# One more step of pipeline lag between the first and second edge layers, with the hidden ring, the drain into the tail and the SBUF budget adapted

A Trainium2 kernel in raw Bass, reviewed for correctness before it was run.

## The reference

~~~python
import numpy as np
import jax
import jax.numpy as jnp
def _softmax(x, axis=-1):
    return jax.nn.softmax(x, axis=axis)
def _gelu(x):
    return jax.nn.gelu(x, approximate=True)
def _silu(x):
    return jax.nn.silu(x)
def _sigmoid(x):
    return jax.nn.sigmoid(x)
def _layernorm(x, axis=-1, eps=1e-05):
    m = jnp.mean(x, axis=axis, keepdims=True)
    v = jnp.var(x, axis=axis, keepdims=True)
    return (x - m) / jnp.sqrt(v + eps)
def _scatter_add(tgt, idx, src, axis=0):
    return tgt.at[idx].add(src)
def _segment_sum(src, seg, n):
    return jax.ops.segment_sum(src, seg, n)
kernel_name = 'mk_gnn_resnorm_d1_gnn_r8_0426aa'
def setup_inputs(seed: int=0):
    np.random.seed(seed)
    _w = jnp.asarray
    def _rec_inputs():
        import jax
        import jax.numpy as jnp
        _gk = jax.random.key(seed)
        x = -0.0009044 + 1 * jax.random.normal(jax.random.fold_in(_gk, 1), (12500, 64), jnp.float32)
        src = jax.random.randint(jax.random.fold_in(_gk, 2), (200000,), 0, 12500, jnp.int32)
        dst = jnp.minimum((12500 * jax.random.uniform(jax.random.fold_in(_gk, 3), (200000,)) ** 2.0).astype(jnp.int32), 99999)
        _o = jnp.argsort(dst, stable=True)
        src = src[_o]
        dst = dst[_o]
        edge_attr_64 = 0.000189758 + 1.00013 * jax.random.normal(jax.random.fold_in(_gk, 11), (200000, 64), jnp.float32)
        edge_weight1 = jax.random.uniform(jax.random.fold_in(_gk, 13), (200000, 1), jnp.float32, 0.0, 4.99999)
        return (x, src, dst, edge_attr_64, edge_weight1)
    x, src, dst, edge_attr_64, edge_weight1 = _rec_inputs()
    def _L0_gnn_setup():
        import jax, jax.numpy as jnp
        import numpy as np
        N_NODES = 3125
        N_EDGES = 100000
        NODE = 64
        EDGE = 64
        CUTOFF = 5.0
        def ssp(x):
            return jax.nn.softplus(x) - jnp.log(2.0)
        key = jax.random.key(seed)
        ks = jax.random.split(key, 12)
        s = 0.1
        return {'node_state': jax.random.normal(ks[0], (N_NODES, NODE), dtype=jnp.float32), 'edges': jax.random.randint(ks[1], (N_EDGES, 2), 0, N_NODES, dtype=jnp.int64 if jax.config.jax_enable_x64 else jnp.int32), 'edge_state': jax.random.normal(ks[2], (N_EDGES, EDGE), dtype=jnp.float32), 'edges_distance': jax.random.uniform(ks[3], (N_EDGES, 1), dtype=jnp.float32) * CUTOFF, 'We1': jax.random.normal(ks[4], (EDGE, NODE), dtype=jnp.float32) * s, 'be1': jnp.zeros((NODE,), dtype=jnp.float32), 'We2': jax.random.normal(ks[5], (NODE, NODE), dtype=jnp.float32) * s, 'be2': jnp.zeros((NODE,), dtype=jnp.float32), 'Wn1': jax.random.normal(ks[6], (2 * NODE, 2 * NODE), dtype=jnp.float32) * s, 'bn1': jnp.zeros((2 * NODE,), dtype=jnp.float32), 'Wn2': jax.random.normal(ks[7], (2 * NODE, NODE), dtype=jnp.float32) * s, 'bn2': jnp.zeros((NODE,), dtype=jnp.float32), 'Ws1': jax.random.normal(ks[8], (NODE, NODE), dtype=jnp.float32) * s, 'bs1': jnp.zeros((NODE,), dtype=jnp.float32), 'Ws2': jax.random.normal(ks[9], (NODE, NODE), dtype=jnp.float32) * s, 'bs2': jnp.zeros((NODE,), dtype=jnp.float32)}
    _L0_gnn_all = _L0_gnn_setup()
    _L0_gnn_in = {k: v for k, v in _L0_gnn_all.items() if k in ('We1', 'be1', 'We2', 'be2', 'Wn1', 'bn1', 'Wn2', 'bn2', 'Ws1', 'bs1', 'Ws2', 'bs2')}
    del _L0_gnn_all
    return {'x': x, 'src': src, 'dst': dst, 'edge_attr_64': edge_attr_64, 'edge_weight1': edge_weight1, 'L0_gnn_We1': _L0_gnn_in['We1'], 'L0_gnn_be1': _L0_gnn_in['be1'], 'L0_gnn_We2': _L0_gnn_in['We2'], 'L0_gnn_be2': _L0_gnn_in['be2'], 'L0_gnn_Wn1': _L0_gnn_in['Wn1'], 'L0_gnn_bn1': _L0_gnn_in['bn1'], 'L0_gnn_Wn2': _L0_gnn_in['Wn2'], 'L0_gnn_bn2': _L0_gnn_in['bn2'], 'L0_gnn_Ws1': _L0_gnn_in['Ws1'], 'L0_gnn_bs1': _L0_gnn_in['bs1'], 'L0_gnn_Ws2': _L0_gnn_in['Ws2'], 'L0_gnn_bs2': _L0_gnn_in['bs2']}
def reference(x, src, dst, edge_attr_64, edge_weight1, L0_gnn_We1, L0_gnn_be1, L0_gnn_We2, L0_gnn_be2, L0_gnn_Wn1, L0_gnn_bn1, L0_gnn_Wn2, L0_gnn_bn2, L0_gnn_Ws1, L0_gnn_bs1, L0_gnn_Ws2, L0_gnn_bs2):
    import jax
    import jax.numpy as jnp
    def _L0_gnn_ref(node_state, edges, edge_state, edges_distance, We1, be1, We2, be2, Wn1, bn1, Wn2, bn2, Ws1, bs1, Ws2, bs2):
        import jax, jax.numpy as jnp
        import numpy as np
        N_NODES = 3125
        N_EDGES = 100000
        NODE = 64
        EDGE = 64
        CUTOFF = 5.0
        def ssp(x):
            return jax.nn.softplus(x) - jnp.log(2.0)
        num_edges = edges.shape[0]
        nodes = node_state[edges].reshape(num_edges, -1)
        gates = ssp(edge_state @ We1 + be1) @ We2 + be2
        soft_cutoff = 1.0 - jax.nn.sigmoid(5.0 * (edges_distance - (CUTOFF - 1.5)))
        gates = gates * soft_cutoff
        h = ssp(nodes @ Wn1 + bn1) @ Wn2 + bn2
        messages = h * gates
        message_sum = jnp.zeros_like(node_state).at[edges[:, 1]].add(messages)
        new_state = node_state + (ssp(message_sum @ Ws1 + bs1) @ Ws2 + bs2)
        return new_state
    edge_index_t = jnp.stack([src, dst], axis=1)
    x = _layernorm(x + _L0_gnn_ref(x, edge_index_t, edge_attr_64, edge_weight1, L0_gnn_We1, L0_gnn_be1, L0_gnn_We2, L0_gnn_be2, L0_gnn_Wn1, L0_gnn_bn1, L0_gnn_Wn2, L0_gnn_bn2, L0_gnn_Ws1, L0_gnn_bs1, L0_gnn_Ws2, L0_gnn_bs2), axis=-1)
    return x
_drawn_inputs = setup_inputs
def setup_inputs(seed=0):
    import zlib
    import numpy as np
    out = dict(_drawn_inputs(seed))
    spreads = {'L0_gnn_be1': (0.0, 0.1),
     'L0_gnn_be2': (0.0, 0.1),
     'L0_gnn_bn1': (0.0, 0.402),
     'L0_gnn_bn2': (0.0, 0.1),
     'L0_gnn_bs1': (0.0, 0.367),
     'L0_gnn_bs2': (0.0, 0.1)}
    factors = {}
    for name, (base, spread) in spreads.items():
        noise = np.random.default_rng([zlib.crc32(name.encode()), seed]).standard_normal(out[name].shape)
        drawn = base * np.exp(spread * noise) if base else spread * noise
        out[name] = jnp.asarray(drawn.astype(out[name].dtype))
    for name, factor in factors.items():
        out[name] = (out[name] * factor).astype(out[name].dtype)
    return out
~~~

## The kernel before

This version passed the check below.

Parts that the change does not touch are left out, as marked.

~~~python
from contextlib import ExitStack
import numpy as np
import concourse.bass as bass
from concourse import mybir
from concourse.alu_op_type import AluOpType as ALU
F32 = mybir.dt.float32
BF16 = mybir.dt.bfloat16
I32 = mybir.dt.int32
U8 = mybir.dt.uint8
ACT = mybir.ActivationFunctionType
AX_X = mybir.AxisListType.X
LN2 = float(np.log(2.0))
P = 128
PAIR = 2 * P
QUAD = 2 * PAIR
HALF = 64
W = 46
RING = 4
ARING = 16
EPS = 1e-5
SHARES = 2
SOON = 2
BRING = 8
ROWS0 = 80
ROWS_EVERY = 24
ROWS_N = 13
ROWS_BEFORE = 30
ROWS_TURN = (12, 8, 12, 12, 8, 12, 12, 8, 12, 12, 8, 12)
HAND = 8
ROWS_FIRST = tuple(sum(ROWS_TURN[:n]) for n in range(len(ROWS_TURN)))
IN_RANGE = "windows' places are the least of N - W and of destinations, which are nodes"
IN_X = "sources are nodes"
def reached(i, n):
    return not isinstance(i, int) or i >= n
def steps(eng, first, last, peel, unroll, body, tail=0):
# ... lines 36 to 50 left out
def gnn_layer(nc, x, src, dst, edge_attr, dist, We1, be1, We2, be2, Wn1, bn1, Wn2, bn2,
              Ws1, bs1, Ws2, bs2, out):
    N, D = x.shape
    E = src.shape[0]
    F = 2 * D
    assert D == 64 and F == P and N > P
    PB = 125
    GN = 4 * PB
    NG = N // GN
    NB = 4 * NG
    assert NG * GN == N
    X_GROUPS = [0, 2, 6, 10, 14, 18, 22, NG]
    NS = len(X_GROUPS) - 1
    X_STEP = {4 * X_GROUPS[n] - 16: n for n in range(2, NS)}
    SB = -(-N // P)
    SB += SB % 2
    NQ = -(-E // QUAD)
    FULL = E // QUAD
    REM = E - FULL * QUAD
    REMP = REM - PAIR
    assert FULL == NQ - 1 and REMP > 0 and PAIR % REMP == 0 and REMP % 64 == 0
    NT = 4 * NQ
    RG = -(-NQ // P)
    RL = NQ - (RG - 1) * P
    assert RG > 1 and RL > 1
    ROW_QUADS = [ROWS0 + ROWS_EVERY * i for i in range(ROWS_N)]
    assert sum(ROWS_TURN) == P and all(n % 4 == 0 for n in ROWS_TURN) and 2 * len(ROWS_TURN) == ROWS_EVERY
    assert ROWS0 % HAND == 0 and ROWS_EVERY % HAND == 0 and ROWS0 >= ROWS_EVERY and ROW_QUADS[-1] < NQ - 4
    STEPS = 8
    NODE0 = 206
    BACK = 4
    EARLY = NG - 3
    TAIL0 = NODE0 + STEPS * EARLY
    assert NODE0 % 2 == 0 and EARLY % 2 == 0 and TAIL0 + STEPS < NQ < TAIL0 + STEPS + 3
    SHARE0 = 4
    SHARE1 = SHARE0 + 4 * (NG - SHARES)
    LATE = 16
    assert SHARES == 2 and SHARE0 % 4 == 0 and SHARE1 % ARING == 0 and SHARE1 < NODE0
    def group_at(s):
        return EARLY + (s - TAIL0) // STEPS, (s - TAIL0) % STEPS
    def rows_of(g):
        return P if g < RG - 1 else RL
    with ExitStack() as ctx:
        ctx.enter_context(nc.allow_non_contiguous_dma(reason="small tables"))
        def sb(name, shape, dt=F32):
            return ctx.enter_context(nc.sbuf_tensor(name, shape, dt))
        def sem(name):
            return ctx.enter_context(nc.semaphore(name))
        rel_tab = nc.dram_tensor("rel_tab", (2, RG * P, PAIR), U8, kind="Internal").ap()
        b_tab = nc.dram_tensor("b_tab", (N, F), F32, kind="Internal").ap()
        w_tab = nc.dram_tensor("w_tab", (1, RG * P * 2), I32, kind="Internal").ap()
        wb_tab = nc.dram_tensor("wb_tab", (1, RG * P * 2), I32, kind="Internal").ap()
# ... lines 103 to 138 left out
        w_i = sb("w_i", [P, RG, 2], I32)
        wb_i = sb("wb_i", [P, RG, 2], I32)
        w_all = sb("w_all", [1, NQ * 2], I32)
        wb_all = sb("wb_all", [1, NQ * 2], I32)
        srcT = sb("srcT", [P, NT], I32)
        relT = sb("relT", [P, NT])
        cutT = sb("cutT", [P, NT])
        spanmax = sb("spanmax", [P, 1])
        flagf = sb("flagf", [1, 2])
        flag_i = sb("flag_i", [1, 2], I32)
        acc = sb("acc", [P, SB * P])
        xs = sb("xs", [P, NB, D])
        xmean = sb("xmean", [P, NB])
        xT = sb("xT", [P, 2, 2, PB])
        xg = sb("xg", [P, 4, D])
        share = sb("share", [P, SHARES, 4, F])
        ea = sb("ea", [P, RING, 2, P])
        ga = sb("ga", [P, ARING, 2, 2, D])
        bw = sb("bw", [P, BRING, F])
        stage = sb("stage", [P, 2, D])
        relb = sb("relb", [P, RING, PAIR], U8)
        ohT = sb("ohT", [P, 2, PAIR])
        oh = sb("oh", [P, RING, 4, W])
        xe = sb("xe", [P, RING, 2, PAIR])
        lg = sb("lg", [P, 2, QUAD + PAIR])
        hid = sb("hid", [P, 2, QUAD + PAIR])
        gcut = sb("gcut", [P, 2, PAIR])
        msg = sb("msg", [P, 2, 4, D])
        rows_f = [rows_i[:, 0].bitcast(F32), rows_i[:, 1].bitcast(F32), rows_d]
        w_bc = rows_i[:, 0].rearrange("p g e -> p (g e)")[:, 0:NQ * 2]
        dstT = rows_i[:, 1].rearrange("p g e -> p (g e)")[:, 0:NT].bitcast(F32)
        dst_i = rows_d[:, :, :].rearrange("p g e -> p (g e)")[:, 0:NT].bitcast(I32)
        row_at = rows_i[0:1, :, :, :].rearrange("p a g e -> p (a g e)")[:, 0:ROWS_N * P]
        gen_flat = sb("gen_flat", [P, 10 * P])
        gen_oh = gen_flat[:, 0:8 * P].rearrange("p (k t w) -> p k t w", k=2, w=P)
        gen_idx = gen_flat[:, 8 * P:8 * P + 8].bitcast(I32)
        gen_rel = gen_flat[:, 9 * P:9 * P + 8].rearrange("p (k t) -> p k t", k=2)
        lgn = sb("lgn", [P, 2 * PB])
        reln = sb("reln", [P, 2 * PB])
        hidn = sb("hidn", [P, 2 * PB])
        sq = sb("sq", [P, 4, D])
        svar, veps, lvar, rstd, rsq, rcor = (sb(n, [P, 4]) for n in ("svar", "veps", "lvar", "rstd", "rsq", "rcor"))
        ps = ctx.enter_context(nc.psum_tensor("ps", [P, 8, 512], F32))
        ps_xe, ps_s = ps[:, 4, :], ps[:, 7, :]
        ps_hg = [ps[:, 6, :], ps[:, 5, :]]
        ps_t = [ps[:, 4, 0:2 * PB], ps[:, 5, 0:2 * PB]]
        ps_sh = [ps[0:PB, 0:2, 0:2 * F], ps[0:PB, 2:4, 0:2 * F]]
        ps_iota = ps_s[:, 3 * P:3 * P + W]
        ps_lt = ps[:, 0:2, 3 * P:3 * P + PB]
# ... lines 188 to 234 left out
        N_DST = 4
        XCOLS = 3 * RG
        @block.sync
        def _(sp):
            def load_tail(t, to, done):
                sp.dma_start(to[0:RL - 1, RG - 1, :],
                             t[(RG - 1) * P * QUAD:FULL * QUAD].rearrange("(r e) -> r e", e=QUAD)).then_inc(done, 16)
                sp.dma_start(to[RL - 1:RL, RG - 1, 0:PAIR],
                             t[FULL * QUAD:FULL * QUAD + PAIR].rearrange("(r e) -> r e", r=1)).then_inc(done, 16)
                sp.dma_start(to[RL - 1:RL, RG - 1, PAIR:QUAD].rearrange("r (k e) -> r k e", e=REMP),
                             t[FULL * QUAD + PAIR:E].rearrange("(r e) -> r e", r=1).unsqueeze(1).broadcast_to(
# ... lines 246 to 249 left out
            sp.dma_start(srcT[:, 0:4 * SOON].rearrange("p (m j) -> p m j", j=2),
                         src[0:SOON * QUAD].rearrange("(m p j) -> p m j", p=P, j=2)).then_inc(ld_soon, 16)
            sp.dma_start(rows_i[:, 0, 0:1, :], head(src, 0, 1)).then_inc(ld_src[0], 16)
            sp.dma_start(rows_i[:, 1, 0:RG - 1, :], head(dst, 0, RG - 1)).then_inc(ld_dst, 16)
# ... lines 254 to 333 left out
            starts = [None] * 8
            def fast_step(q, v):
                if v % 2:
                    return
# ... lines 338 to 351 left out
            def general_step(q, u):
# ... lines 353 to 355 left out
                sp.wait_ge(ld_soon, 16)
                sp.dma_start(gen_idx[:, 0:4], srcT[:, bass.ds(q * 4, 4)]).then_inc(g_idx, 16)
                sp.dma_start(gen_idx[:, 4:8], dst_i[:, bass.ds(q * 4, 4)]).then_inc(g_idx, 16)
                if u % 2 == 0 and reached(q, RING):
                    load_ea(q, u)
# ... lines 361 to 373 left out
            with sp.Else():
                sp.sem_inc(handed, (ROWS0 - ARING) // HAND * 16)
                sp.wait_ge(row_e, XCOLS)
                sp.dma_start(row_at.rearrange("p (i e) -> p i e", e=P),
                             src[(ROWS0 + 1 - ROWS_EVERY) * QUAD:(ROW_QUADS[-1] + 1) * QUAD].rearrange(
                                 "(a i e) -> a i e", a=1, e=ROWS_EVERY * QUAD)[:, :, (ROWS_EVERY - 1) * QUAD + PAIR + 1:ROWS_EVERY * QUAD:2]).then_inc(ld_row, 16)
                for q in range(BRING):
                    fast_step(q, q)
# ... lines 382 to 397 left out
        def _(pool):
# ... lines 399 to 407 left out
            def gather_rows(to, idx, done):
                for t in range(4):
                    gather(to, idx, t, done)
            def fast_step(q):
                if q == 0:
                    pool.wait_ge(ld_soon, 16)
# ... lines 414 to 445 left out
        def _(pe):
            pe.wait_ge(consts, 2)
            def transpose_rows(k, g, n):
# ... lines 449 to 451 left out
                for t in range(4):
                    first = (t // 2) * PAIR + t % 2
                    mm = pe.transpose(ps[:, 6 + n % 2, t * P:t * P + rows],
                                      rows_f[k][0:rows, g, first:first + PAIR - 1:2], ident[0:rows, 0:rows])
                mm.then_inc(row_t, 1)
            def turn(g):
                pe.wait_ge(ld_x[0], 16)
                for h in range(2):
                    mm = pe.transpose(ps_t[g % 2][:, h * PB:(h + 1) * PB],
                                      xs[0:PB, 4 * g + 2 * h:4 * g + 2 * h + 2, :].rearrange("p c d -> p (c d)"),
                                      ident[0:PB, 0:PB])
                mm.then_inc(t_mm, 1)
            def shares(g):
                pe.wait_ge(t_e, g + 1)
                for h in range(2):
                    for c in range(2):
                        half = slice(c * D, (c + 1) * D)
                        mm = pe.matmul(ps_sh[g % 2][:, c, h * F:(h + 1) * F], xT[half, g % 2, h, :], wn1[half, 1, :],
                                       start=True, stop=True)
                mm.then_inc(sh_mm, 1)
            pe.wait_ge(src_rows, 1)
            transpose_rows(0, 0, 0)
# ... lines 474 to 500 left out
            for hg in ps_hg:
                mm = pe.matmul(hg, ident[:, :], bsum[:, :, :, :].rearrange("p h k d -> p (h k d)"), start=True, stop=True)
            mm.then_inc(hg_set, 1)
            pe.wait_ge(sh_act, SHARES)
            pe.wait_ge(sh_dve, SHARES)
            def transposes(q, v):
                u = v % RING
                pe.wait_ge(s_ea[u - u % 2], per_ring(q, u, RING, 16) + (16 if isinstance(q, int) and q == NQ - 1 else 0))
                pe.wait_ge(s_ga[v], per_ring(q, v, ARING, 64))
                if v % HAND == 0 and reached(q, ARING):
# ... lines 511 to 515 left out
                for j in range(2):
                    mm = pe.transpose(ps_xe[:, PAIR + j * P:PAIR + (j + 1) * P],
                                      ga[:, v, j, :, :].rearrange("p k d -> p (k d)"), ident[:, :])
                mm.then_inc(xe_t, 1)
            def gates_in(u, slot):
                for j in range(2):
# ... lines 522 to 526 left out
            def share_turn(s):
                pe.wait_ge(xg_b, s)
                for h in range(2):
                    mm = pe.transpose(ps_lt[:, h, :], xg[0:PB, 2 * h:2 * h + 2, :].rearrange("p c d -> p (c d)"),
                                      ident[0:PB, 0:PB])
                mm.then_inc(lt_mm, 4)
            def share_half(s, h):
                pe.wait_ge(lt_e, s - (2 * h + 1))
                for c in range(2):
                    half = slice(c * D, (c + 1) * D)
                    mm = pe.matmul(ps_lsh[:, c, :], xT[half, 0, h, :], wn1[half, 1, :], start=True, stop=True,
                                   skip_group_check=True)
                mm.then_inc(ls_mm, 2)
            def share_step(s, off):
                if off == 0:
                    share_turn(s)
                if off % 2 == 1:
                    share_half(s, off // 2)
            def front(q, v, node=None, share_off=None):
                u, b = v % RING, v % BRING
                pe.wait_ge(xe_e, q + 1)
                if reached(q, 2):
                    pe.wait_ge(hid_b, q - 1)
                pe.wait_ge(oht_b, q + 1)
                pe.wait_ge(s_bw[b - b % 2], per_ring(q, b, BRING, 64) - (32 if isinstance(q, int) and q == NQ - 1 else 0))
                for end in range(2):
                    for k in range(2):
                        half = slice(k * D, (k + 1) * D)
                        near = slice(k * HALF, k * HALF + W)
                        weights, rows = (wn1[half, 0, :], xe[half, u, 1, :]) if end == 0 else (bw[near, b, :], ohT[near, u % 2, :])
                        pe.matmul(ps[:, 2 * (u % 2) + k, 0:PAIR], weights, rows,
                                  start=(end == 0), stop=(end == 1), skip_group_check=True)
                if node is not None:
                    node_step(q, *node)
                if share_off is not None:
                    share_step(q, share_off)
                gates_in(u, u).then_inc(z_mm, 1)
            def mid(q, u, hg):
                pe.wait_ge(hid_b, q + 1)
                pe.wait_ge(filled, q + 1)
                for t in range(4):
                    pe.matmul(hg[:, t * D:(t + 1) * D], hid[:, u % 2, t * P:(t + 1) * P], wn2[:, :],
                              start=False, stop=False, skip_group_check=True)
                gates = hg[:, PAIR:2 * PAIR].rearrange("p (k j d) -> p k j d", k=2, j=2)
                for j in range(2):
                    mm = pe.matmul(gates[:, :, j, :], hid[:, u % 2, QUAD + j * P:QUAD + (j + 1) * P],
                                   we2[:, :].rearrange("p (k d) -> p k d", k=2),
                                   start=False, stop=(j == 1), skip_group_check=True)
                mm.then_inc(hg_mm, 1)
            def back(q, u, sums=ps_s):
                pe.wait_ge(oh_b, q + 1 if isinstance(q, int) and q == NQ - 1 else q + 2)
                pe.wait_ge(msg_b, q + 1)
                if reached(q, 1) and sums is ps_s:
                    pe.wait_ge(flushed, q)
                for j in range(2):
                    for k in range(2):
                        mm = pe.matmul(sums[k * D:(k + 1) * D, 0:W], msg[:, u % 2, 2 * k + j, :],
                                       oh[:, u, 2 * k + j, :], start=(j == 0), stop=(j == 1))
                mm.then_inc(sc_mm, 1)
            def node_hidden(g, hidden_units=ps_h):
                sums = acc[:, bass.ds(g * GN, GN)].rearrange("f (p b) -> f b p", b=4)
                for h in range(2):
                    for c in range(2):
                        mm = pe.matmul(hidden_units[:, c, :], ws1d[:, h, :, :].rearrange("f i d -> f (i d)"), sums[:, 2 * h + c, :],
                                       start=(h == 0), stop=(h == 1), skip_group_check=True)
                mm.then_inc(h_mm, 1)
            def node_out(g, y=ps_y):
                pe.wait_ge(h_b, g + 1)
                if reached(g, 1):
                    pe.wait_ge(y_add, g)
                for c in range(2):
                    mm = pe.matmul(y[:, c, :], hidn[:, c * PB:(c + 1) * PB],
                                   ws2d[:, :, :].rearrange("f h d -> f (h d)"), start=True, stop=True)
                mm.then_inc(y_mm, 1)
            def node_step(s, g, off):
                if off == 0:
                    pe.wait_ge(flushed, s - BACK)
                    node_hidden(g)
                if off == 3:
                    node_out(g)
            def fast_step(s, v, node=None, share_off=None):
                known = isinstance(s, int)
                u = v % RING
                if known and s == 0:
                    transposes(0, 0)
                    transposes(1, 1)
                if not known or s < NQ:
                    front(s, v, node, share_off)
                if not known or s + 2 < NQ:
                    transposes(s + 2, (v + 2) % ARING)
                if not known or s >= 3:
                    back(s - 3, (u - 3) % RING)
                if not known or 1 <= s <= NQ:
                    mid(s - 1, (u - 1) % RING, ps_hg[(u - 1) % 2])
            def general_step(q, u):
                pe.wait_ge(s_ea[u - u % 2], per_ring(q, u, RING, 16) + (16 if isinstance(q, int) and q == NQ - 1 else 0))
                pe.wait_ge(g_a, q * 128 + 128)
                if reached(q, 1):
                    pe.wait_ge(xe_e, q)
                for k in range(2):
                    pe.transpose(ps_xe[:, k * P:(k + 1) * P], ea[:, u, k, :], ident[:, :])
                for end in range(2):
                    for j in range(2):
                        mm = pe.transpose(ps[:, 4 + end, PAIR + j * P:PAIR + (j + 1) * P],
                                          ga[:, end, j, :, :].rearrange("p k d -> p (k d)"), ident[:, :])
                mm.then_inc(xe_t, 1)
                pe.wait_ge(xe_e, q + 1)
                if reached(q, 2):
                    pe.wait_ge(hid_b, q - 1)
                for end in range(2):
# ... lines 637 to 640 left out
                gates_in(u, 0).then_inc(z_mm, 1)
                mid(q, u, ps_hg[0])
                with pe.Fori(0, SB // 2) as b:
                    for k in range(2):
# ... lines 645 to 647 left out
                        for t in range(4):
                            mm = pe.matmul(ps_s[0:D, 0:P], msg[:, u % 2, t, :], gen_oh[:, k, t, :],
                                           start=(t == 0), stop=(t == 3))
                        mm.then_inc(g_mm[k], 1)
            general = general_of(pe)
            with pe.If(general):
# ... lines 654 to 658 left out
            with pe.Else():
                for s in range(SHARE0):
                    fast_step(s, s)
                for s in range(SHARE0, ARING):
                    fast_step(s, s, None, s % 4)
                with pe.Fori(ARING, SHARE1 - ARING + 1, ARING) as s:
                    for u in range(ARING):
                        fast_step(s + u, u, None, u % 4)
                steps(pe, SHARE1, NODE0, 0, ARING, fast_step)
                with pe.Fori(0, EARLY - 1, 2) as g:
                    for u in range(2 * STEPS):
                        fast_step(g * STEPS + (NODE0 + u), (NODE0 + u) % ARING, (g + u // STEPS, u % STEPS))
                for s in range(TAIL0, NQ):
                    front(s, s % ARING, group_at(s) if s < NQ - 1 else None)
                    if TAIL0 < s < NQ - 1:
                        transposes(s + 1, (s + 1) % ARING)
                    back(s - 3, (s - 3) % RING)
                    mid(s - 1, (s - 1) % RING, ps_hg[(s - 1) % 2])
                back(NQ - 3, (NQ - 3) % RING)
                pe.wait_ge(flushed, NQ - 1 - BACK)
                node_hidden(NG - 2, ps_h_end)
                mid(NQ - 1, (NQ - 1) % RING, ps_hg[(NQ - 1) % 2])
                back(NQ - 2, (NQ - 2) % RING)
                node_out(NG - 2, ps_y_end)
                back(NQ - 1, (NQ - 1) % RING, ps_s_end)
                pe.wait_ge(flushed, NQ)
                pe.wait_ge(h_relu, NG - 1)
                node_hidden(NG - 1, ps_h_end)
                node_out(NG - 1, ps_y_end)
        @block.scalar
        def _(act):
# ... lines 690 to 702 left out
            for h in range(2):
                half = slice(h * D, (h + 1) * D)
                act.dma_start(we1[half, :], We1).then_inc(ld_bd, 16)
                act.dma_start(we2[half, half], We2).then_inc(ld_bd, 16)
            act.dma_start(wn2[:, :], Wn2).then_inc(ld_w, 16)
            act.dma_start(we2s[:, :], We2).then_inc(ld_w, 16)
            act.dma_start(bn1c[:, :], col(bn1)).then_inc(ld_w, 16)
# ... lines 710 to 774 left out
            def logs(q, u):
                act.wait_ge(z_exp, q + 1)
                act.activation(lg[:, u % 2, :], lg[:, u % 2, :], ACT.Ln, bias=1.0).then_inc(z_ln, 1)
            def fill(q, hg, ring):
                if reached(q, ring):
                    act.wait_ge(msg_b, q - (ring - 1))
                act.copy(hg, bsum[:, :, :, :].rearrange("p h k d -> p (h k d)")).then_inc(filled, 1)
            def share_rows(s):
                act.copy(xg[0:PB, :, :], xs[0:PB, bass.ds(s + 2 - SHARE0 + 4 * SHARES, 4), :]).then_inc(xg_b, 4)
# ... lines 784 to 786 left out
            def fast_step(q, u, node=None, share_off=None):
                if isinstance(q, int) and q == 0:
                    evacuate(0, 0)
                    evacuate(1, 1)
                sizes(q, u)
                if share_off == 0:
                    share_turned(q)
                if node is not None and node[1] == 0:
                    node_sizes(node[0])
                if not isinstance(q, int) or q + 2 < NQ:
                    evacuate(q + 2, (u + 2) % RING)
                exps(q, u)
                fill(q, ps_hg[u % 2], 2)
                logs(q, u)
                if share_off == 2:
                    share_rows(q)
                if node is not None:
                    node_step(*node)
            def general_step(q, u):
                act.wait_ge(xe_t, q + 1)
                act.copy(xe[:, 0, :, :].rearrange("p h e -> p (h e)"), ps_xe[:, :])
                act.copy(xe[:, 1, 1, :], ps[:, 5, PAIR:2 * PAIR]).then_inc(xe_e, 1)
                fill(q, ps_hg[0], 1)
                sizes(q, u)
                exps(q, u)
# ... lines 812 to 844 left out
            with act.Else():
                for s in range(ARING):
                    if s == SHARE0 - 2:
                        act.wait_ge(ld_x[1], 16)
                    fast_step(s, s % RING, None, s % 4 if s >= 2 else None)
                for n in range(2, NS):
                    act.wait_ge(ld_x[n], 16)
                    with act.Fori(4 * X_GROUPS[n] - 8, 4 * X_GROUPS[n + 1] - 11, 4) as s:
                        for u in range(4):
                            fast_step(s + u, u, None, u)
                for s in range(SHARE1 - 4, SHARE1):
                    fast_step(s, s % RING, None, 0 if s % 4 == 0 else None)
                steps(act, SHARE1, NODE0, 0, RING, fast_step)
                with act.Fori(0, EARLY) as g:
                    for u in range(STEPS):
                        fast_step(g * STEPS + (NODE0 + u), (NODE0 + u) % RING, (g, u))
                for q in range(TAIL0, NQ):
                    node = group_at(q) if q < NQ - 1 else None
                    sizes(q, q % RING)
                    if node is not None and node[1] == 0:
                        node_sizes(node[0])
                    if TAIL0 < q < NQ - 1:
                        evacuate(q + 1, (q + 1) % RING)
                    exps(q, q % RING)
                    fill(q, ps_hg[q % 2], 2)
                    logs(q, q % RING)
                    if node is not None:
                        node_step(*node)
                node_sizes(NG - 2, ps_h_end)
                node_log(NG - 2)
                node_square(NG - 2)
                node_sizes(NG - 1, ps_h_end)
                node_log(NG - 1)
                node_root(NG - 2)
                node_square(NG - 1)
                node_root(NG - 1)
        @block.vector
        def _(dve):
            chain = [0]
# ... lines 884 to 974 left out
            def pick(q, u):
                dve.wait_ge(s_rel[u - u % 2], per_ring(q, u, RING, 16))
                if reached(q, 2):
                    dve.wait_ge(z_mm, q - 1)
                dve.tensor_scalar(ohT[:, u % 2, :], relb[:, u, :], iota_p[:, 0:1], None,
                                  ALU.is_equal).then_inc(oht_b, 1)
            def one_hot(q, u):
                if reached(q, 2):
                    dve.wait_ge(sc_mm, q - 1)
                dve.tensor_tensor(oh[:, u, :, :], ps_iota.unsqueeze(1).broadcast_to([P, 4, W]),
                                  relT[:, quad_cols(q)].unsqueeze(2).broadcast_to([P, 4, W]), ALU.is_equal).then_inc(oh_b, 1)
            def hidden(q, u):
                dve.wait_ge(z_ln, q + 1)
                if reached(q, 2):
                    dve.wait_ge(hg_mm, q - 1)
                dve.scalar_tensor_tensor(
                    out=hid[:, u % 2, 0:QUAD].rearrange("p (k e) -> p k e", k=2),
                    in0=ps[:, 2 * (u % 2):2 * (u % 2) + 2, 0:PAIR], scalar=neg_b[:, 0:1],
                    in1=lg[:, u % 2, 0:QUAD].rearrange("p (k e) -> p k e", k=2), op0=ALU.max, op1=ALU.add)
                dve.scalar_tensor_tensor(
                    out=hid[:, u % 2, QUAD:QUAD + PAIR].rearrange("p (j e) -> p j e", j=2),
                    in0=ps[:, 2 * (u % 2):2 * (u % 2) + 2, PAIR:PAIR + P], scalar=neg_b[:, 1:2],
                    in1=lg[:, u % 2, QUAD:QUAD + PAIR].rearrange("p (j e) -> p j e", j=2), op0=ALU.max, op1=ALU.add).then_inc(hid_b, 1)
            def message(q, u, hg, scattered=sc_mm):
                dve.wait_ge(hg_mm, q + 1)
                dve.tensor_tensor(gcut[:, u % 2, :].rearrange("p (t d) -> p t d", d=D),
                                  hg[:, PAIR:2 * PAIR].rearrange("p (t d) -> p t d", d=D),
                                  cutT[:, quad_cols(q)].unsqueeze(2).broadcast_to([P, 4, D]),
                                  ALU.mult).then_inc(gc_b, 1)
                dve.wait_ge(gc_b, q + 1)
                if scattered is not None:
                    if reached(q, 2):
                        dve.wait_ge(scattered, q - 1)
                dve.tensor_tensor(msg[:, u % 2, :, :].rearrange("p t d -> p (t d)"), hg[:, 0:PAIR],
                                  gcut[:, u % 2, :], ALU.mult).then_inc(msg_b, 1)
            places = [None] * (2 * RING)
            def load_places(q, n):
                _, places[0:2 * n] = nc.values_load_multi_w_load_instructions(
                    w_all[0:1, bass.ds(q * 2, 2 * n)], engines=(mybir.EngineType.DVE,), min_val=0, max_val=N - W,
                    skip_runtime_bounds_check_because=IN_RANGE)
            def flush(q, at, sums=ps_s):
                firsts = places[2 * at:2 * at + 2]
                dve.wait_ge(sc_mm, q + 1)
                if reached(q, 1):
                    dve.wait_ge(flushed, q)
                for k in range(2):
                    half = slice(k * D, (k + 1) * D)
                    ins = dve.tensor_tensor(acc[half, bass.ds(firsts[k], W)], acc[half, bass.ds(firsts[k], W)],
                                            sums[half, 0:W], ALU.add)
                ins.then_inc(flushed, 1)
            def share_half(s, g, half, slot, h):
                dve.wait_ge(ls_mm, s - SHARE0)
                if h == 0:
                    dve.wait_ge(sh_st[slot], half * 16)
                dve.tensor_copy(share[0:PB, slot, 2 * h:2 * h + 2, :], ps_lsh).then_inc(ls_b, 2)
            def fast_step(s, u, node=None, shares=None, at=None):
                known = isinstance(s, int)
                if known and s == 0:
                    pick(0, 0)
                    pick(1, 1)
                if shares is not None:
                    dve.wait_ge(z_ln, s)
                    share_half(s, *shares)
                if node is not None and node[1] == 4:
                    dve.wait_ge(z_ln, s)
                    node_add(node[0])
                if not known or 1 <= s <= NQ:
                    hidden(s - 1, (u - 1) % RING)
                if not known or 2 <= s <= NQ + 1:
                    message(s - 2, (u - 2) % RING, ps_hg[(u - 2) % 2])
                if node is not None:
                    node_step(*node)
                if not known or s + 2 < NQ:
                    pick(s + 2, (u + 2) % RING)
                if not known or 1 <= s <= NQ:
                    one_hot(s - 1, (u - 1) % RING)
                if not known or s >= 3:
                    if at is None or at == 0:
                        load_places(s - 3, 1 if at is None else RING)
                    flush(s - 3, at or 0)
            ACC3 = -(-SB * P // 3)
            def center(k):
                dve.tensor_reduce(xmean[0:PB, bass.ds(k * 4, 4)], xs[0:PB, bass.ds(k * 4, 4), :], AX_X,
                                  ALU.add).then_inc(x_sum, 1)
                dve.wait_ge(x_sum, k + 1)
                dve.scalar_tensor_tensor(out=xs[0:PB, bass.ds(k * 4, 4), :], in0=xs[0:PB, bass.ds(k * 4, 4), :],
                                         scalar=2.0, in1=bs2r[0:PB, :].unsqueeze(1).broadcast_to([PB, 4, D]),
                                         op0=ALU.mult, op1=ALU.add).then_inc(x_two, 1)
                dve.wait_ge(x_two, k + 1)
                dve.scalar_tensor_tensor(
                    out=xs[0:PB, bass.ds(k * 4, 4), :],
                    in0=xmean[0:PB, bass.ds(k * 4, 4)].unsqueeze(2).broadcast_to([PB, 4, D]),
                    scalar=-2.0 / D, in1=xs[0:PB, bass.ds(k * 4, 4), :], op0=ALU.mult, op1=ALU.add).then_inc(xc_ready, 1)
            def general_step(q, u):
                hidden(q, u)
                message(q, u, ps_hg[0], None)
                link2 = q * (SB // 2)
                dve.tensor_copy(gen_rel[:, 0, :], dstT[:, quad_cols(q)]).then_inc(g_rel, 1)
                with dve.Fori(0, SB // 2) as b:
                    for k in range(2):
                        done = q * SB + b * 2 + k + 1 + q
                        dve.wait_ge(g_rel, done)
                        dve.tensor_tensor(gen_oh[:, k, :, :], iota_n[:, :].unsqueeze(1).broadcast_to([P, 4, P]),
                                          gen_rel[:, k, :].unsqueeze(2).broadcast_to([P, 4, P]),
                                          ALU.is_equal).then_inc(g_oh[k], 1)
                        dve.tensor_scalar(gen_rel[:, 1 - k, :], gen_rel[:, k, :], float(P), None,
# ... lines 1081 to 1145 left out
            with dve.Else():
# ... lines 1147 to 1152 left out
                def four_steps(k, half, slot, last, this):
                    for u in range(RING):
                        shares = None
                        if u == 0 and last:
                            shares = (k, half - (1 - slot), 1 - slot, 1)
                        if u == 2 and this:
                            shares = (k + 1, half, slot, 0)
                        fast_step(k * RING + u, u, None, shares, None if isinstance(k, int) else u)
                    center(k - 1)
                four_steps(1, 1, 0, False, True)
                dve.wait_ge(ld_row, 16)
                dve.tensor_scalar(row_at, row_at, float(D * 4), None, ALU.mult).then_inc(row_ready, 1)
                with dve.Fori(1, NG // 2) as m:
                    four_steps(m * 2, m, 1, True, True)
                    four_steps(m * 2 + 1, m + 1, 0, True, True)
                four_steps(NG - 1, NG // 2, 1, True, False)
                four_steps(NG, NG // 2 + 1, 0, False, False)
                steps(dve, (NG + 1) * RING, NODE0, 0, RING,
                      lambda s, u: fast_step(s, u, at=None if isinstance(s, int) else u))
                with dve.Fori(0, EARLY) as g:
                    for u in range(STEPS):
                        fast_step(g * STEPS + (NODE0 + u), (NODE0 + u) % RING, (g, u), None, u % RING)
                for s in range(TAIL0, NQ):
                    fast_step(s, s % RING, group_at(s))
                load_places(NQ - 3, 3)
                message(NQ - 2, (NQ - 2) % RING, ps_hg[(NQ - 2) % 2])
                hidden(NQ - 1, (NQ - 1) % RING)
                one_hot(NQ - 1, (NQ - 1) % RING)
                flush(NQ - 3, 0)
                node_hidden(NG - 2)
                message(NQ - 1, (NQ - 1) % RING, ps_hg[(NQ - 1) % 2])
                flush(NQ - 2, 1)
                flush(NQ - 1, 2, ps_s_end)
                node_add(NG - 2, ps_y_end)
                node_sum(NG - 2)
                node_hidden(NG - 1)
# ... lines 1189 to 1192 left out
_INS = ["x", "src", "dst", "edge_attr_64", "edge_weight1"] + [
    "L0_gnn_" + n for n in ("We1", "be1", "We2", "be2", "Wn1", "bn1", "Wn2", "bn2", "Ws1", "bs1", "Ws2", "bs2")]
def kernel(**inputs):
# ... lines 1196 to 1201 left out
    for name in _INS:
        a = _np.ascontiguousarray(inputs[name])
        arrays[f"in_{name}_dram"] = a
        args.append(nc.dram_tensor(f"in_{name}_dram", a.shape, _mybir.dt.from_np(a.dtype), kind="ExternalInput").ap())
    n, d = inputs["x"].shape
    out = nc.dram_tensor("out_0_dram", (n, d), _mybir.dt.float32, kind="ExternalOutput").ap()
# ... lines 1208 to 1211 left out
~~~

## The change

The steady loop of the fast path gives the second edge-layer matmuls one step more of slack. TensorE runs `mid` two steps and `back` four steps behind `front`, and the bias fill, message, one-hot and flush move by the same one step. `hid` grows from two slots to `RING` so that a hidden block can wait longer, and `BACK` becomes 5 to match the later flush. At `TAIL0` the engines run one catch-up quad, so the existing short-lag tail stays as it was. The general path's one-hot buffer moves into `bw`, which pays for most of the larger `hid`.

~~~diff
--- before.py
+++ after.py
@@ -77,9 +77,9 @@
     assert sum(ROWS_TURN) == P and all(n % 4 == 0 for n in ROWS_TURN) and 2 * len(ROWS_TURN) == ROWS_EVERY
     assert ROWS0 % HAND == 0 and ROWS_EVERY % HAND == 0 and ROWS0 >= ROWS_EVERY and ROW_QUADS[-1] < NQ - 4
     STEPS = 8
     NODE0 = 206
-    BACK = 4
+    BACK = 5
     EARLY = NG - 3
     TAIL0 = NODE0 + STEPS * EARLY
     assert NODE0 % 2 == 0 and EARLY % 2 == 0 and TAIL0 + STEPS < NQ < TAIL0 + STEPS + 3
     SHARE0 = 4
@@ -160,20 +160,20 @@
         ohT = sb("ohT", [P, 2, PAIR])
         oh = sb("oh", [P, RING, 4, W])
         xe = sb("xe", [P, RING, 2, PAIR])
         lg = sb("lg", [P, 2, QUAD + PAIR])
-        hid = sb("hid", [P, 2, QUAD + PAIR])
+        hid = sb("hid", [P, RING, QUAD + PAIR])
         gcut = sb("gcut", [P, 2, PAIR])
         msg = sb("msg", [P, 2, 4, D])
         rows_f = [rows_i[:, 0].bitcast(F32), rows_i[:, 1].bitcast(F32), rows_d]
         w_bc = rows_i[:, 0].rearrange("p g e -> p (g e)")[:, 0:NQ * 2]
         dstT = rows_i[:, 1].rearrange("p g e -> p (g e)")[:, 0:NT].bitcast(F32)
         dst_i = rows_d[:, :, :].rearrange("p g e -> p (g e)")[:, 0:NT].bitcast(I32)
         row_at = rows_i[0:1, :, :, :].rearrange("p a g e -> p (a g e)")[:, 0:ROWS_N * P]
-        gen_flat = sb("gen_flat", [P, 10 * P])
-        gen_oh = gen_flat[:, 0:8 * P].rearrange("p (k t w) -> p k t w", k=2, w=P)
-        gen_idx = gen_flat[:, 8 * P:8 * P + 8].bitcast(I32)
-        gen_rel = gen_flat[:, 9 * P:9 * P + 8].rearrange("p (k t) -> p k t", k=2)
+        gen_flat = sb("gen_flat", [P, 32])
+        gen_oh = bw[:, :, :].rearrange("p (k t) w -> p k t w", k=2)
+        gen_idx = gen_flat[:, 0:8].bitcast(I32)
+        gen_rel = gen_flat[:, 16:24].rearrange("p (k t) -> p k t", k=2)
         lgn = sb("lgn", [P, 2 * PB])
         reln = sb("reln", [P, 2 * PB])
         hidn = sb("hidn", [P, 2 * PB])
         sq = sb("sq", [P, 4, D])
@@ -564,13 +564,13 @@
             def mid(q, u, hg):
                 pe.wait_ge(hid_b, q + 1)
                 pe.wait_ge(filled, q + 1)
                 for t in range(4):
-                    pe.matmul(hg[:, t * D:(t + 1) * D], hid[:, u % 2, t * P:(t + 1) * P], wn2[:, :],
+                    pe.matmul(hg[:, t * D:(t + 1) * D], hid[:, u % RING, t * P:(t + 1) * P], wn2[:, :],
                               start=False, stop=False, skip_group_check=True)
                 gates = hg[:, PAIR:2 * PAIR].rearrange("p (k j d) -> p k j d", k=2, j=2)
                 for j in range(2):
-                    mm = pe.matmul(gates[:, :, j, :], hid[:, u % 2, QUAD + j * P:QUAD + (j + 1) * P],
+                    mm = pe.matmul(gates[:, :, j, :], hid[:, u % RING, QUAD + j * P:QUAD + (j + 1) * P],
                                    we2[:, :].rearrange("p (k d) -> p k d", k=2),
                                    start=False, stop=(j == 1), skip_group_check=True)
                 mm.then_inc(hg_mm, 1)
             def back(q, u, sums=ps_s):
@@ -613,12 +613,12 @@
                 if not known or s < NQ:
                     front(s, v, node, share_off)
                 if not known or s + 2 < NQ:
                     transposes(s + 2, (v + 2) % ARING)
-                if not known or s >= 3:
-                    back(s - 3, (u - 3) % RING)
-                if not known or 1 <= s <= NQ:
-                    mid(s - 1, (u - 1) % RING, ps_hg[(u - 1) % 2])
+                if not known or s >= 4:
+                    back(s - 4, u)
+                if not known or s >= 2:
+                    mid(s - 2, (u - 2) % RING, ps_hg[u % 2])
             def general_step(q, u):
                 pe.wait_ge(s_ea[u - u % 2], per_ring(q, u, RING, 16) + (16 if isinstance(q, int) and q == NQ - 1 else 0))
                 pe.wait_ge(g_a, q * 128 + 128)
                 if reached(q, 1):
@@ -671,8 +671,11 @@
                 for s in range(TAIL0, NQ):
                     front(s, s % ARING, group_at(s) if s < NQ - 1 else None)
                     if TAIL0 < s < NQ - 1:
                         transposes(s + 1, (s + 1) % ARING)
+                    if s == TAIL0:
+                        back(s - 4, s % RING)
+                        mid(s - 2, (s - 2) % RING, ps_hg[s % 2])
                     back(s - 3, (s - 3) % RING)
                     mid(s - 1, (s - 1) % RING, ps_hg[(s - 1) % 2])
                 back(NQ - 3, (NQ - 3) % RING)
                 pe.wait_ge(flushed, NQ - 1 - BACK)
@@ -795,9 +798,10 @@
                     node_sizes(node[0])
                 if not isinstance(q, int) or q + 2 < NQ:
                     evacuate(q + 2, (u + 2) % RING)
                 exps(q, u)
-                fill(q, ps_hg[u % 2], 2)
+                if not isinstance(q, int) or q >= 1:
+                    fill(q - 1, ps_hg[(u - 1) % 2], 2)
                 logs(q, u)
                 if share_off == 2:
                     share_rows(q)
                 if node is not None:
@@ -865,10 +869,12 @@
                         node_sizes(node[0])
                     if TAIL0 < q < NQ - 1:
                         evacuate(q + 1, (q + 1) % RING)
                     exps(q, q % RING)
-                    fill(q, ps_hg[q % 2], 2)
+                    fill(q - 1 if q == TAIL0 else q, ps_hg[(q - 1 if q == TAIL0 else q) % 2], 2)
                     logs(q, q % RING)
+                    if q == TAIL0:
+                        fill(q, ps_hg[q % 2], 2)
                     if node is not None:
                         node_step(*node)
                 node_sizes(NG - 2, ps_h_end)
                 node_log(NG - 2)
@@ -984,16 +990,16 @@
                 dve.tensor_tensor(oh[:, u, :, :], ps_iota.unsqueeze(1).broadcast_to([P, 4, W]),
                                   relT[:, quad_cols(q)].unsqueeze(2).broadcast_to([P, 4, W]), ALU.is_equal).then_inc(oh_b, 1)
             def hidden(q, u):
                 dve.wait_ge(z_ln, q + 1)
-                if reached(q, 2):
-                    dve.wait_ge(hg_mm, q - 1)
+                if reached(q, RING):
+                    dve.wait_ge(hg_mm, q - (RING - 1))
                 dve.scalar_tensor_tensor(
-                    out=hid[:, u % 2, 0:QUAD].rearrange("p (k e) -> p k e", k=2),
+                    out=hid[:, u % RING, 0:QUAD].rearrange("p (k e) -> p k e", k=2),
                     in0=ps[:, 2 * (u % 2):2 * (u % 2) + 2, 0:PAIR], scalar=neg_b[:, 0:1],
                     in1=lg[:, u % 2, 0:QUAD].rearrange("p (k e) -> p k e", k=2), op0=ALU.max, op1=ALU.add)
                 dve.scalar_tensor_tensor(
-                    out=hid[:, u % 2, QUAD:QUAD + PAIR].rearrange("p (j e) -> p j e", j=2),
+                    out=hid[:, u % RING, QUAD:QUAD + PAIR].rearrange("p (j e) -> p j e", j=2),
                     in0=ps[:, 2 * (u % 2):2 * (u % 2) + 2, PAIR:PAIR + P], scalar=neg_b[:, 1:2],
                     in1=lg[:, u % 2, QUAD:QUAD + PAIR].rearrange("p (j e) -> p j e", j=2), op0=ALU.max, op1=ALU.add).then_inc(hid_b, 1)
             def message(q, u, hg, scattered=sc_mm):
                 dve.wait_ge(hg_mm, q + 1)
@@ -1026,9 +1032,9 @@
                 dve.wait_ge(ls_mm, s - SHARE0)
                 if h == 0:
                     dve.wait_ge(sh_st[slot], half * 16)
                 dve.tensor_copy(share[0:PB, slot, 2 * h:2 * h + 2, :], ps_lsh).then_inc(ls_b, 2)
-            def fast_step(s, u, node=None, shares=None, at=None):
+            def fast_step(s, u, node=None, shares=None, at=None, late=1):
                 known = isinstance(s, int)
                 if known and s == 0:
                     pick(0, 0)
                     pick(1, 1)
@@ -1039,20 +1045,25 @@
                     dve.wait_ge(z_ln, s)
                     node_add(node[0])
                 if not known or 1 <= s <= NQ:
                     hidden(s - 1, (u - 1) % RING)
-                if not known or 2 <= s <= NQ + 1:
-                    message(s - 2, (u - 2) % RING, ps_hg[(u - 2) % 2])
+                if known and s == TAIL0:
+                    message(s - 3, (u - 3) % RING, ps_hg[(u - 3) % 2])
+                    one_hot(s - 2, (u - 2) % RING)
+                    load_places(s - 4, 1)
+                    flush(s - 4, 0)
+                if not known or s >= 2 + late:
+                    message(s - 2 - late, (u - 2 - late) % RING, ps_hg[(u - 2 - late) % 2])
                 if node is not None:
                     node_step(*node)
                 if not known or s + 2 < NQ:
                     pick(s + 2, (u + 2) % RING)
-                if not known or 1 <= s <= NQ:
-                    one_hot(s - 1, (u - 1) % RING)
-                if not known or s >= 3:
+                if not known or s >= 1 + late:
+                    one_hot(s - 1 - late, (u - 1 - late) % RING)
+                if not known or s >= 3 + late:
                     if at is None or at == 0:
-                        load_places(s - 3, 1 if at is None else RING)
-                    flush(s - 3, at or 0)
+                        load_places(s - 3 - late, 1 if at is None else RING)
+                    flush(s - 3 - late, at or 0)
             ACC3 = -(-SB * P // 3)
             def center(k):
                 dve.tensor_reduce(xmean[0:PB, bass.ds(k * 4, 4)], xs[0:PB, bass.ds(k * 4, 4), :], AX_X,
                                   ALU.add).then_inc(x_sum, 1)
@@ -1172,9 +1183,9 @@
                 with dve.Fori(0, EARLY) as g:
                     for u in range(STEPS):
                         fast_step(g * STEPS + (NODE0 + u), (NODE0 + u) % RING, (g, u), None, u % RING)
                 for s in range(TAIL0, NQ):
-                    fast_step(s, s % RING, group_at(s))
+                    fast_step(s, s % RING, group_at(s), late=0)
                 load_places(NQ - 3, 3)
                 message(NQ - 2, (NQ - 2) % RING, ps_hg[(NQ - 2) % 2])
                 hidden(NQ - 1, (NQ - 1) % RING)
                 one_hot(NQ - 1, (NQ - 1) % RING)
~~~

## The check

The check is the build for the chip, then a run in the instruction-level simulator with its race detector on. The run must end, and the outputs must be finite and agree with the reference within bounds. The ways it can end:

A. it passes
B. a data race: two accesses to the same memory (SBUF, PSUM or DRAM) that nothing orders, a PSUM bank conflict among them
C. a semaphore race: a wait that different increments can meet, or an increment or clear that is not ordered with a wait and can change what the wait sees
D. deadlock or hang: instructions wait on each other for ever, whether the build finds the cycle, the simulator stops, or the run times out
E. NaN or inf turns up in an output or on the way
F. wrong values: finite, but they differ from the reference by more than the check allows
G. a read of memory that was never written or still holds another tile's data, or an access out of bounds
H. the build refuses the kernel: no space, an operand or instruction that the hardware rules do not allow, or a check of the builder such as low-precision accumulation
I. the chip stops the program with an error

## The review, before the run

Sizes: `NQ` = 391, `NG` = 25, `EARLY` = 22, `TAIL0` = 382.

**Steady-state waits.** At step s:
- TensorE runs front(s), transposes(s+2), back(s-4), mid(s-2).
- ScalarE runs fill(s-1) before logs(s).
- VectorE runs hidden(s-1), message(s-3), pick(s+2), one_hot(s-2), flush(s-4).

TensorE's back(s-4) and mid(s-2) need only VectorE and ScalarE step s-1. message(s-3) needs mid(s-3) and back(s-5), both in TensorE step s-1. fill(s-1) needs message(s-3), which needs logs(s-1). No cycle appears.

`mid` used to wait for hidden(s-1) within step s. The next `front` recovers that order with `pe.wait_ge(hid_b, q - 1)` before any matmul into banks 0-3. The node and share matmuls sit inside `front`, so they stay covered.

**`hid`.** Four slots, and both sides index `u % RING`. hidden(q) waits `hg_mm >= q - 3`, so mid(q-4), the last reader of the slot, is done.

**Banks 5 and 6.** message(q-2), fill(q), mid(q) and message(q) are chained through `msg_b`, `filled` and `hg_mm`. Parities agree: `ps_hg[u % 2]` for mid(s-2), `(u - 1) % 2` for fill, `(u - 2 - late) % 2` for message. The first fill is now at q = 1 and the first mid at s = 2. The same chain covers reuse of `gcut`.

**Bank 7.** `ps_iota` shares it with the sums. back(q) waits `oh_b >= q + 2` and `flushed >= q`, and one_hot(q+2) waits `sc_mm >= q + 1`. one_hot and flush moved together, so the alternation holds. The start is right too: back(0) at step 4 needs one_hot(1) and message(0), both in VectorE step 3.

**Places.** `load_places(s - 3 - late, ...)` and `flush(s - 3 - late, at)` move together. A load at `at == 0` covers quads s-4 to s-1, which the four flushes consume.

**Join at 382.** Step 381 ends with back(377), mid(379), fill(380), message(378), one_hot(379) and flush(377).
- TensorE then does back(378), mid(380), back(379), mid(381).
- VectorE does hidden(381), message(379), one_hot(380), flush(378), message(380), one_hot(381), flush(379).
- ScalarE does fill(381), logs(382), fill(382).

back(379) needs message(379), one_hot(380) and flush(378), which need only mid(379) and back(378). mid(381) needs fill(381), which waits `msg_b >= 380`, met by message(379). fill(382) waits for message(380), which waits for mid(380), already issued. No quad is skipped or repeated, and from 383 the old order resumes.

**`acc` reads.** node_hidden(g) now waits `flushed >= 201 + 8g`. Destinations follow 12500·r², so group g ends near quad 390.6·sqrt((g+1)/25). The tight cases are g = 21 (366.4 against 369), g = 22 (374.7 against 377) and g = 23 (382.7 against 385). The spread is about 0.2 quad. Later windows start above the group: quad 377 starts near 11643 against 11500. No later flush overlaps the read.

**General path.** `gen_oh` has the right shape over `bw` (2·4 rows of 128 fp32), and the visible fast-path reads of `bw` are in the other branch. These inputs should stay on the fast path: 256 edges span about 32 destinations at most, against W = 46.

**Least trust: SBUF space.** `hid` grows by 6144 bytes per partition and `gen_flat` shrinks by 4992, a net 1152. The visible tiles, with `rows_i` and `rows_d` inferred from their views, come to roughly 199,000 bytes. The Trainium skill's SBUF page gives about 208 KiB usable, 212,992 bytes. That leaves about 14 KB for the weights, identity, iotas and biases in the omitted lines, which look nearer 10 KB. An omitted use of `gen_flat` beyond column 32 would also stop the build, and none is visible.

Numerics are unchanged: the same operations run in the same order for each quad.

Chances: A 0.83, B 0.04, C 0.01, D 0.03, E 0.01, F 0.02, G 0.01, H 0.05, I 0.00.

Forecast: A.

## The result

The version passed the check. It also gave the right result on a Trainium2 chip.

## An earlier try

An earlier version of this change was refused by the build:

~~~text
AssertionError: ran out of SBUF while allocating tensor gen_flat (dt.float32[128, 1280]); need 5120B, have 5024B (base=224320, top=229344)
  line 1219, in kernel: gnn_layer(nc, *args, out)
  line 172, in gnn_layer: gen_flat = sb("gen_flat", [P, 10 * P])
  line 96, in sb: return ctx.enter_context(nc.sbuf_tensor(name, shape, dt))
~~~

From that version to this one:

~~~diff
--- before.py
+++ after.py
@@ -163,22 +163,22 @@
         lg = sb("lg", [P, 2, QUAD + PAIR])
         hid = sb("hid", [P, RING, QUAD + PAIR])
         gcut = sb("gcut", [P, 2, PAIR])
         msg = sb("msg", [P, 2, 4, D])
         rows_f = [rows_i[:, 0].bitcast(F32), rows_i[:, 1].bitcast(F32), rows_d]
         w_bc = rows_i[:, 0].rearrange("p g e -> p (g e)")[:, 0:NQ * 2]
         dstT = rows_i[:, 1].rearrange("p g e -> p (g e)")[:, 0:NT].bitcast(F32)
         dst_i = rows_d[:, :, :].rearrange("p g e -> p (g e)")[:, 0:NT].bitcast(I32)
         row_at = rows_i[0:1, :, :, :].rearrange("p a g e -> p (a g e)")[:, 0:ROWS_N * P]
-        gen_flat = sb("gen_flat", [P, 10 * P])
-        gen_oh = gen_flat[:, 0:8 * P].rearrange("p (k t w) -> p k t w", k=2, w=P)
-        gen_idx = gen_flat[:, 8 * P:8 * P + 8].bitcast(I32)
-        gen_rel = gen_flat[:, 9 * P:9 * P + 8].rearrange("p (k t) -> p k t", k=2)
+        gen_flat = sb("gen_flat", [P, 32])
+        gen_oh = bw[:, :, :].rearrange("p (k t) w -> p k t w", k=2)
+        gen_idx = gen_flat[:, 0:8].bitcast(I32)
+        gen_rel = gen_flat[:, 16:24].rearrange("p (k t) -> p k t", k=2)
         lgn = sb("lgn", [P, 2 * PB])
         reln = sb("reln", [P, 2 * PB])
         hidn = sb("hidn", [P, 2 * PB])
         sq = sb("sq", [P, 4, D])
         svar, veps, lvar, rstd, rsq, rcor = (sb(n, [P, 4]) for n in ("svar", "veps", "lvar", "rstd", "rsq", "rcor"))
         ps = ctx.enter_context(nc.psum_tensor("ps", [P, 8, 512], F32))
         ps_xe, ps_s = ps[:, 4, :], ps[:, 7, :]
         ps_hg = [ps[:, 6, :], ps[:, 5, :]]
         ps_t = [ps[:, 4, 0:2 * PB], ps[:, 5, 0:2 * PB]]
~~~

## Which parts matter

Each of these was run through the same check:

- the change without its part at lines 81 to 164 (from `BACK = 4`) of the kernel before: was refused by the build ("IndexError: index 2 for dimension 1 is out of range [0, 2) for [128, 2, 768]. Note bass does not support negative indexing. /   line 654, in _: steps(pe, 0, NQ, RING, RING, general_step, tail=1) /   line 40, in steps: body(i, i % unroll)")
- the change without its part at lines 172 to 572 (from `gen_flat = sb("gen_flat", [P, 10 * P])`) of the kernel before: was refused by the build ("AssertionError: ran out of SBUF while allocating tensor gen_flat (dt.float32[128, 1280]); need 5120B, have 5024B (base=224320, top=229344) /   line 1219, in kernel: gnn_layer(nc, *args, out) /   line 172, in gnn_layer: gen_flat = sb("gen_flat", [P, 10 * P])")
- the change without its part at lines 799 to 991 (from `fill(q, ps_hg[u % 2], 2)`) of the kernel before: deadlocked ("DeadlockException: Deadlock detected! / simulate(): machine quiescent with 8 timeline(s) still parked — deadlock: /   core 0 I-15474: parked on SemWait { wait: SyncWait { sync_type: semaphore, id: 183, ant_name: Some("hid_b"), wait_mode: sem_ge_imm, wait_value: Some(3), wait_reg: None }, receive_overhead_ns: 12 }")

## Why

**Fill before log.** This is a tight order, and the third run with a part left out supports it. ScalarE's step q now issues `fill(q - 1, ps_hg[(u - 1) % 2], 2)` ahead of `logs(q, u)`. That fill waits for message(q-3)'s reader side, `msg_b >= q - 2`. message(q-3) is in VectorE step q, behind hidden(q-1), whose wait on ScalarE is for logs(q-1). ScalarE has already passed logs(q-1).

With the old `fill(q, ps_hg[u % 2], 2)` the order closes on itself. By code order, fill(2) stands before logs(2) and waits `msg_b >= 1`, that is message(0). message(0) stands after hidden(2) in VectorE step 3, and hidden(2) waits `z_ln >= 3`, that is logs(2). So ScalarE and VectorE wait for each other. TensorE comes to front(4), whose `hid_b` wait has the value 3, and waits as a bystander. The run reported a wait on `hid_b` with `wait_value: Some(3)`. That part also restored the tail fill, the old `hg_mm` wait and one `hid` index. The cycle through the fill is a reading, but it gives the reported value.

**`hid` ring.** mid(q) now runs one step later, so a block may have to outlive more writes. hidden(q) waits `hg_mm, q - (RING - 1)`, so mid(q-4) has read the slot. Writer and reader both use `u % RING`. With the old two-slot tensor the build refused index 2 of `[128, 2, 768]`, raised from `general_step`. An index left at `u % 2` in `mid` alone would read another quad's slot for two of every four quads (not run alone).

**SBUF.** `hid` grows by 6144 bytes per partition. The earlier try had 5024 bytes left where `gen_flat` wanted 5120, and the run without lines 172 to 572 stopped at the same numbers. Placing `gen_oh` in `bw` cuts `gen_flat` to 128 bytes. The tensors after it in the printed code (`lgn` to `rcor`) need another 4120 bytes before padding. From base 224320 that ends at 228568, below the top of 229344, so the fit is close.

**Banks 5 and 6.** mid(s-2) uses `ps_hg[u % 2]`, the fill `(u - 1) % 2` and the message `(u - 2 - late) % 2`. Each is the parity of its own quad. `filled`, `hg_mm` and `msg_b` chain fill, mid, message and the next fill of the same bank.

**Bank 7.** `ps_iota` lies beside the sums. back(q) waits `oh_b >= q + 2`, one_hot(q+2) waits `sc_mm >= q + 1`, and back(q+1) waits `flushed >= q + 1`. Delaying one_hot and flush together kept this alternation.

**Join at `TAIL0` = 382.** TensorE adds back(378) and mid(380) before back(379) and mid(381). VectorE adds message(379), one_hot(380) and flush(378) before message(380). ScalarE does fill(381), logs(382), fill(382). Every quad occurs once. Dropping one engine's extra would leave its counter one short for good (not run).

**`BACK`.** With 5, node_hidden at step s waits for flush(s-6), two VectorE steps earlier, the same distance as before. Keeping 4 would wait for flush(s-5), still issued a step earlier, so it looks safe (not run alone, since the run without it stopped on `hid`). Too large a value lets the wait fall short of a group's end. Group 22 ends near quad 374.7 and the wait is `flushed >= 377`; with a `BACK` of 8 it would be `flushed >= 374`, short of the group's end (not run).

**Not settled.** No run shown isolates the TensorE or VectorE catch-up lines, `BACK`, or the single indices. The general path is built, as the IndexError shows. No run above shows it executed with `gen_oh` in `bw`.

## On a chip

The check counts a PSUM bank conflict that nothing orders among its data races, and it reported none. The order matters on the chip, because the chip does not arbitrate two engines' accesses to one bank and quadrant but reports an error and can return wrong data; this rests on the Trainium skill's page on PSUM. Here the run on the chip gave the right result, which supports the ordering for these inputs but says nothing of the general path or of speed.

## The review in hindsight

The forecast was right. The deciding step was the steady-state check, "fill(s-1) needs message(s-3), which needs logs(s-1)". That is the link that breaks when the fill stays undelayed, and the left-out run deadlocked with a wait that this reading gives. The step at the join, "No quad is skipped or repeated", was worked out with numbers for all three engines, and the pass agrees.

SBUF was rightly named the least trusted place, and the net growth of 1152 bytes was right. The margin was not. The review put about 14 KB free against tensors "which look nearer 10 KB", so roughly 4 KB spare. The earlier try's message, with base 224320 and top 229344, leaves at most 776 bytes once the visible remaining tensors are counted. The tensors that the review had to estimate are in omitted lines, so the guess could not have been made exact. But the budget was nearer to refusal than the review's arithmetic suggested.

## What to carry to other kernels

When a pipeline stage is delayed by a step, check everything that shares a buffer or bank with it on every engine, and, where it needs a change, delay it too, as the fill, message, one-hot and flush were here, deepen the ring between, as with `hid`, or adjust its wait, as with `BACK`. Then check each in-order queue for an instruction that waits on something which itself stands behind a later instruction of that queue. The run with the old fill deadlocked, by the reading above in just that way, with the reported wait on `hid_b` belonging to a bystander. Size every ring for the longer life and charge its bytes to the SBUF budget: one deeper ring was enough to stop the build, 96 bytes short at `gen_flat`.
